# A change to a kernel

A Trainium2 kernel in raw Bass. Each change is traced through the code before it is run; then its result is given, and at the end why.

## The inputs

The reference program's inputs, by name, type and shape:

~~~text
x: float32 [50000, 64]
src: int32 [25000]
dst: int32 [25000]
edge_attr_16: float32 [25000, 16]
edge_attr_3: float32 [25000, 3]
edge_type_8: int32 [25000]
node_type_2: int32 [50000]
L0_gnn_W: float32 [4, 16, 64]
L0_gnn_W_edge: float32 [4, 16, 16]
L0_gnn_a: float32 [4, 48]
L0_gnn_ln_scale: float32 [64]
L0_gnn_ln_bias: float32 [64]
L1_gnn_We1: float32 [129, 64]
L1_gnn_be1: float32 [64]
L1_gnn_We2: float32 [64, 64]
L1_gnn_be2: float32 [64]
L1_gnn_Wa: float32 [64, 1]
L1_gnn_ba: float32 [1]
L1_gnn_Wn1: float32 [128, 64]
L1_gnn_bn1: float32 [64]
L1_gnn_Wn2: float32 [64, 64]
L1_gnn_bn2: float32 [64]
L2_gnn_W_self: float32 [64, 64]
L2_gnn_W_groups: float32 [2, 64, 64]
L3_gnn_W_self: float32 [64, 64]
L3_gnn_b_self: float32 [64]
L3_gnn_W: float32 [8, 64, 64]
L3_gnn_att_src: float32 [8, 64]
L3_gnn_att_dst: float32 [8, 64]
L3_gnn_bias: float32 [8, 64]
~~~

## The kernel

This version passes the check below. Parts that the changes do not touch are left out, as marked.

~~~python
from contextlib import ExitStack
import concourse.bass as bass
from concourse import mybir
F32 = mybir.dt.float32
BF16 = mybir.dt.bfloat16
I32 = mybir.dt.int32
ALU = mybir.AluOpType
ACT = mybir.ActivationFunctionType
AX = mybir.AxisListType
N = 50000
E = 25000
D = 64
P = 125
EJ = E // P
# ... lines 15 to 19 left out
R = 8
H = 4
HF = 16
LO = 256
HB = 98
# ... lines 25 to 28 left out
assert P * EJ == E and P * NK == N and 2 * HB * LO >= N and CH % 2 == 0 and NCH % 2 == 0
class Count:
    def __init__(self, sem):
        self.sem, self.n = sem, 0
    def up(self, ins):
        self.n += 1
        return ins.then_inc(self.sem, 1)
# ... lines 36 to 38 left out
    def __init__(self, sem, per, base=0, g=None):
        self.sem, self.per, self.base, self.n, self.g = sem, per, base, 0, g
    def up(self, ins):
        self.n += 1
        assert self.n <= self.per
        return ins.then_inc(self.sem, 1)
# ... lines 45 to 50 left out
class Graph:
    def __init__(self, nc, args, ctx):
        self.nc, self.ctx, self.a = nc, ctx, args
        self.sems, self.raised = {"waits_passed": ctx.enter_context(nc.semaphore("waits_passed"))}, []
    def sem(self, name):
        if name not in self.sems:
            self.sems[name] = self.ctx.enter_context(self.nc.semaphore(name))
        self.raised.append(self.sems[name])
        return self.sems[name]
    def once(self, name):
        return self.ctx.enter_context(self.nc.semaphore(name))
    def passed(self, eng):
        eng.sem_inc(self.sems["waits_passed"], 1)
# ... lines 64 to 71 left out
    def sb(self, name, shape, dt=F32, ctx=None):
        t = (ctx or self.ctx).enter_context(self.nc.sbuf_tensor(name, shape, dt))
        return t
    def ps(self, name, shape, dt=F32, ctx=None):
        return ctx.enter_context(self.nc.psum_tensor(name, shape, dt))
def weights(g):
    g.ident = g.sb("ident", [128, 128])
    g.identb = g.sb("identb", [128, 128], BF16)
# ... lines 80 to 100 left out
def load_and_constants(g):
# ... lines 102 to 105 left out
    with ExitStack() as ctx:
        sb = lambda n, s, d=F32: g.sb(n, s, d, ctx)
# ... lines 108 to 117 left out
        hl = sb("hl", [P, 4, EJ], I32); iot = sb("iot", [P, LO], I32)
        shift = sb("shift", [D, 128])
        ps = g.ps("prep_ps", [128, 512], F32, ctx)
        ps2 = g.ps("prep_ps2", [128, 512], F32, ctx)
        ps3 = g.ps("prep_ps3", [128, 512], F32, ctx)
        L = [0]
        PREP = 9
        with nc.Block() as block:
            @block.sync
            def _(sp):
# ... lines 128 to 144 left out
                for b, n in enumerate(("L0_gnn_ln_scale", "L0_gnn_ln_bias")):
                    load(g.lnw[:, b, :], row(a[n]).broadcast_to([P, D]))
                load(g.w1a[:, :], a["L1_gnn_We1"][0:2 * D, :])
                load(g.w1r[:, :], a["L1_gnn_We1"][2 * D:2 * D + 1, :].broadcast_to([P, D]))
# ... lines 149 to 152 left out
                load(g.ba[:, :], row(a["L1_gnn_ba"]).broadcast_to([D, 1]))
# ... lines 154 to 163 left out
                load(att3[0:D, :], a["L3_gnn_att_src"].rearrange("r f -> (r f)").rearrange("(a n) -> a n", a=1).broadcast_to([D, R * D]))
                load(att3[D:128, :], a["L3_gnn_att_dst"].rearrange("r f -> (r f)").rearrange("(a n) -> a n", a=1).broadcast_to([D, R * D]))
# ... lines 166 to 168 left out
            def _(pool):
# ... lines 170 to 173 left out
                pool_n.up(pool.iota(iot[:, :], pattern=[[1, LO]], base=0, channel_multiplier=0))
# ... lines 175 to 186 left out
            def _(v):
                def up(ins):
                    v_n.up(ins)
                v.wait_ge(pc, PREP)
                v.wait_ge(ld, L[0])
                up(v.tensor_copy(g.identb[:, :], g.ident[:, :]))
# ... lines 193 to 195 left out
                up(v.tensor_tensor(wea[:, :, :], we[:, :].unsqueeze(1).broadcast_to([D, H, HF]),
                                   abd[:, 2, :].unsqueeze(2).broadcast_to([D, H, HF]), ALU.mult))
                up(v.tensor_copy(g.wa[:, :], wacol[:, 0:1].broadcast_to([D, D])))
# ... lines 199 to 210 left out
                for s, idx in enumerate((di, si)):
                    up(v.tensor_scalar(hl[:, 2 * s, :], idx[:, :], 8, None, ALU.logical_shift_right))
                    up(v.tensor_scalar(hl[:, 2 * s + 1, :], idx[:, :], LO - 1, None, ALU.bitwise_and))
                up(v.memset(g.keys[:, :, EJ:], 0.0))
                up(v.tensor_copy(g.iota[:, :], iot[:, :]))
                up(v.tensor_copy(g.iotaf[:, :], iot[0:P, 0:R]))
                v_n.here(v)
                up(v.tensor_copy(g.keys[:, :, 0:EJ], hl[:, :, :]))
                v.wait_ge(tc, 3)
                up(v.tensor_copy(g.w0[0:D, 0:D], ps[0:D, 0:D]))
                up(v.tensor_scalar(g.w0[D:128, 0:D], ps[D:128, 0:D], -1.0, None, ALU.mult))
# ... lines 222 to 226 left out
                up(v.tensor_copy(g.n1[0:D, :], ps[0:D, 0:D]))
# ... lines 228 to 232 left out
                for h in range(H):
                    up(v.tensor_tensor(tmp[:, :, :], ea[:, :, :],
                                       wvb[:, h, :].unsqueeze(1).broadcast_to([P, EJ, 16]), ALU.mult))
# ... lines 236 to 240 left out
                up(v.tensor_tensor(g.n3[0:D, :], ps[0:D, 0:D], g.ident[0:D, 0:D], ALU.add))
# ... lines 242 to 250 left out
                up(v.tensor_copy(g.b4[:, :].rearrange("p (k d) -> p k d", k=NG),
                                 bsum[:, :].unsqueeze(1).broadcast_to([1, NG, D])))
# ... lines 253 to 255 left out
            def _(t):
# ... lines 257 to 259 left out
                t_n.up(t.transpose(ps[:, 0:D], wd[:, :, :].rearrange("p b i -> p (b i)"), g.ident[0:D, 0:D]))
# ... lines 261 to 266 left out
                t_n.up(t.transpose(ps[0:D, 0:D], ws2[:, :], g.ident[0:D, 0:D]))
                t_n.up(t.matmul(ps3[:, 0:R], shift[:, :], u3[0:D, 0:R], start=True, stop=True))
def histogram(g):
    sem = g.sem
    onehot, used, filled, zeroed = sem("hist_onehot"), sem("hist_used"), sem("hist_filled"), sem("hist_zeros")
    vc, tc = sem("base_vector"), sem("base_tensor")
    with ExitStack() as ctx:
        hi = [g.sb(f"h_hi{b}", [P, 2, 2 * HB], BF16, ctx) for b in range(2)]
        lo = [g.sb(f"h_lo{b}", [P, 2, LO], BF16, ctx) for b in range(2)]
        zero = g.sb("h_zero", [P, 512], BF16, ctx)
        incl = g.sb("incl", [HB, 2, 2, LO], F32, ctx)
        total = g.sb("row_total", [HB, 2, 2], F32, ctx)
        prev = g.sb("row_prev", [HB, 2, 2], F32, ctx)
        before = g.sb("before", [HB, HB], F32, ctx)
        cnt = [g.ps(f"count{s}", [HB, 512], F32, ctx) for s in range(2)]
        rows = g.ps("rows", [HB, 4], F32, ctx)
        with g.nc.Block() as block:
            @block.vector
            def _(v):
                v.memset(zero[:, :], 0.0).then_inc(zeroed, 1)
                v.sem_inc(used, 2)
                with v.Fori(0, EJ // 2) as i:
                    for b in range(2):
                        j = i * 2 + b
                        v.wait_ge(used, j + 1)
                        for s in range(2):
                            v.tensor_scalar(hi[b][:, s, :], g.iota[:, 0:2 * HB],
                                            g.keys[:, 2 * s, bass.ds(j, 1)], None, ALU.is_equal)
                            last = v.tensor_scalar(lo[b][:, s, :], g.iota[:, :],
                                                   g.keys[:, 2 * s + 1, bass.ds(j, 1)], None, ALU.is_equal)
                        last.then_inc(onehot, 1)
                n = Count(vc)
                n.up(v.memset(prev[:, :, :], 0.0))
                v.wait_ge(filled, 1)
                n.here(v)
                for s in range(2):
                    for h in range(2):
                        n.up(v.tensor_tensor_scan(incl[:, s, h, :], g.ones[0:HB, 0:1].broadcast_to([HB, LO]),
                                                  cnt[s][:, h * LO:(h + 1) * LO], 0.0, ALU.mult, ALU.add))
                n.here(v)
                n.up(v.tensor_copy(total[:, :, :], incl[:, :, :, LO - 1]))
                n.here(v)
                n.up(v.tensor_copy(prev[:, :, 1], total[:, :, 0]))
                v.wait_ge(tc, 1)
                for s in range(2):
                    n.up(v.tensor_tensor(g.base[:, s, :], incl[:, s, :, :].rearrange("p h l -> p (h l)"),
                                         cnt[s][:, :], ALU.subtract))
                n.here(v)
                for s in range(2):
                    for h in range(2):
                        k = 2 * s + h
                        n.up(v.tensor_scalar(g.base[:, s, h * LO:(h + 1) * LO],
                                             g.base[:, s, h * LO:(h + 1) * LO], rows[:, k:k + 1], None, ALU.add))
            @block.gpsimd
            def _(pool):
                n = Count(g.sem("before_mask"))
                n.up(pool.memset(before[:, :], 1.0))
                n.here(pool)
                n.up(pool.affine_select(out=before[:, :], in_=before[:, :], compare_op=ALU.is_gt, fill=0.0,
                                        base=0, pattern=[[1, HB]], channel_multiplier=-1))
                g.before_sem = n.sem
                n.up(pool.memset(g.strict[:, :], 1.0))
                n.here(pool)
                n.up(pool.affine_select(out=g.strict[:, :], in_=g.strict[:, :], compare_op=ALU.is_gt, fill=0.0,
                                        base=0, pattern=[[1, P]], channel_multiplier=-1))
            @block.tensor
            def _(t):
                t.wait_ge(zeroed, 1)
                for s in range(2):
                    t.matmul(cnt[s][:, :], zero[:, 0:HB], zero[:, :], start=True, stop=False,
                             skip_group_check=True)
                with t.Fori(0, EJ // 2) as i:
                    for b in range(2):
                        t.wait_ge(onehot, i * 2 + b + 1)
                        for s in range(2):
                            for h in range(2):
                                last = t.matmul(cnt[s][:, h * LO:(h + 1) * LO], hi[b][:, s, h * HB:(h + 1) * HB],
                                                lo[b][:, s, :], start=False, stop=False, skip_group_check=True)
                        last.then_inc(used, 1)
                for s in range(2):
                    last = t.matmul(cnt[s][:, :], zero[:, 0:HB], zero[:, :], start=False, stop=True,
                                    skip_group_check=True)
                last.then_inc(filled, 1)
                t.wait_ge(g.before_sem, 2)
                t.wait_ge(vc, 7)
                t.matmul(rows[:, :], before[:, :], total[:, :, :].rearrange("p s h -> p (s h)"),
                         start=True, stop=False)
                t.matmul(rows[:, :], g.ones[0:HB, 0:HB], prev[:, :, :].rearrange("p s h -> p (s h)"),
# ... lines 355 to 385 stand in the diff
        with g.nc.Block() as block:
            @block.vector
            def _(v):
# ... lines 389 to 472 stand in the diff
                            for k in range(RC):
                                pool.indirect_dma_start(
                                    out=g.sorted[s][:, :],
                                    out_offset=bass.IndirectOffsetOnAxis(ap=pidx[b][:, s, k:k + 1], axis=0),
                                    in_=stage[b][:, k, :], in_offset=None,
                                    bounds_check=E - 1, oob_is_err=False).then_inc(sent[b], 16)
                for b in range(2):
                    pool.wait_ge(sent[b], EJ * 16)
            @block.sync
            def _(sp):
                sp.wait_ge(zeroed, 2)
                with sp.Fori(0, NK // 16) as i:
                    for b in range(2):
                        k = i * 16 + 8 * b
                        sp.wait_ge(x_out[b], i * 16)
                        sp.dma_start(cp[b][:, :, 0, :], xin[:, bass.ds(k, 8), :]).then_inc(x_in[b], 16)
                    for b in range(2):
                        k = i * 16 + 8 * b
                        sp.wait_ge(x_in[b], i * 16 + 16)
                        sp.dma_start(t0[:, bass.ds(k, 8), :, :], cp[b][:, :, :, :]).then_inc(x_out[b], 16)
                for b in range(2):
                    sp.wait_ge(x_out[b], NK // 16 * 16)
def read_orders(g):
    ld, pc, vc = g.sem("orders_loaded"), g.sem("orders_pool"), g.sem("orders_vector")
    with ExitStack() as ctx:
        nxt = [g.sb(f"next{s}", [P, 1], F32, ctx) for s in range(2)]
        prv = [g.sb(f"prev{s}", [P, 1], F32, ctx) for s in range(2)]
        rec = [g.sb(f"sorted_rec{s}", [P, EJ, REC], F32, ctx) for s in range(2)]
        same = g.sb("same_next", [P, EJ], F32, ctx)
        rowf = g.sb("rowf", [P, EJ], F32, ctx)
        with g.nc.Block() as block:
            @block.gpsimd
            def _(pool):
                for s in range(2):
                    pool.memset(nxt[s][:, :], -1.0).then_inc(pc, 1)
                    pool.memset(prv[s][:, :], -1.0).then_inc(pc, 1)
            @block.sync
            def _(sp):
                sp.wait_ge(pc, 4)
                for s, f in ((0, DST), (1, SRC)):
                    flat = g.sorted[s].rearrange("(p j) r -> p j r", p=P)
                    sp.dma_start(rec[s][:, :, :], flat).then_inc(ld, 16)
                    sp.dma_start(prv[s][1:P, :], flat[0:P - 1, EJ - 1, f:f + 1],
                                 allow_slow_non_contiguous=True).then_inc(ld, 16)
                    sp.dma_start(nxt[s][0:P - 1, :], flat[1:P, 0, f:f + 1],
                                 allow_slow_non_contiguous=True).then_inc(ld, 16)
            @block.vector
            def _(v):
                n = Count(vc)
                v.wait_ge(ld, 96)
                for s, f in ((0, DST), (1, SRC)):
                    key = rec[s][:, :, f]
                    for k, e in ((0, SRC), (1, DST)):
                        n.up(v.tensor_copy(g.row1[s][:, k, :], rec[s][:, :, e]))
                        n.up(v.tensor_scalar(g.row2[s][:, k, :], rec[s][:, :, e], 2.0, None, ALU.mult))
                    n.up(v.tensor_tensor(g.cont[s][:, 1:], key[:, 1:], key[:, 0:EJ - 1], ALU.is_equal))
                    n.up(v.tensor_tensor(g.cont[s][:, 0:1], key[:, 0:1], prv[s][:, :], ALU.is_equal))
                    n.here(v)
                    n.up(v.tensor_tensor(same[:, 0:EJ - 1], key[:, 0:EJ - 1], key[:, 1:], ALU.is_equal))
                    n.up(v.tensor_tensor(same[:, EJ - 1:], key[:, EJ - 1:], nxt[s][:, :], ALU.is_equal))
                    n.up(v.tensor_scalar(rowf[:, :], key, 2.0, 1.0, ALU.mult, ALU.add))
                    n.here(v)
                    n.up(v.scalar_tensor_tensor(rowf[:, :], same[:, :], SKIP, rowf[:, :], ALU.mult, ALU.add))
                    if s == 0:
                        n.up(v.tensor_copy(g.goes_on[:, :], same[:, :]))
                    n.here(v)
                    n.up(v.tensor_copy(g.out_row[s][:, :], rowf[:, :]))
                    n.up(v.tensor_tensor_scan(g.open[s][:, :], g.cont[s][:, :], g.ones[0:P, 0:1].broadcast_to([P, EJ]),
                                              1.0, ALU.mult, ALU.mult))
                    n.here(v)
                n.up(v.tensor_copy(g.etype[:, :], rec[0][:, :, TYPE]))
                n.up(v.tensor_copy(g.radial[:, :], rec[1][:, :, RADIAL]))
                n.up(v.tensor_copy(g.attn[:, :, :], rec[0][:, :, ATT:ATT + H].rearrange("p j h -> p h j")))
                n.here(v)
def gather(pool, g, name, rows, table, i, b, c, idx, dst, free, ready, n, sides, width=D):
    pool.wait_ge(free, c + 1)
    g.passed(pool)
    for k in range(sides):
        n.up(pool.tensor_copy(idx[:, k, :], rows[:, k, bass.ds(c * G, G)]))
    n.here(pool, i)
    for t in range(G):
        for k in range(sides):
            pool.indirect_dma_start(out=dst[:, t, k * width:(k + 1) * width], out_offset=None, in_=table,
                                    in_offset=bass.IndirectOffsetOnAxis(ap=idx[:, k, t:t + 1], axis=0),
                                    bounds_check=2 * N - 1 if table is not g.x_rows else N - 1,
                                    oob_is_err=False).then_inc(ready[b], 16)
def edges(g, layer):
    sem = lambda n: g.sem(f"{n}_e")
    row_free, row_ready, copied = sem("rows_free"), [g.once(f"rows_ready{b}_e{layer}") for b in range(2)], sem("idx_copied")
    turned, turned_out, turned_free = sem("turned"), sem("turned_out"), sem("turned_free")
# ... lines 563 to 565 left out
    with ExitStack() as ctx:
        sb = lambda n, s, d=F32: g.sb(f"{n}_e{layer}", s, d, ctx)
        ps = lambda n, s, d=F32: g.ps(f"{n}_e{layer}", s, d, ctx)
# ... lines 569 to 571 left out
        tp = [ps(f"tp{b}", [128, G * P]) for b in range(2)]
        src_rows = (g.row1 if layer == 0 else g.row2)[order]
        table = {0: g.x_rows, 1: g.tab[1], 3: g.tab[3]}.get(layer)
        if layer == 0:
            W = D + 2 * H
            out = [ps(f"out{b}", [P, G, W]) for b in range(2)]
        if layer == 1:
            out = [ps(f"out{b}", [P, G, D]) for b in range(2)]
            h_ps = [ps(f"h{k}", [D, G * P]) for k in range(3)]
# ... lines 581 to 584 left out
        if layer == 2:
            lrow = [sb(f"lrow{b}", [P, G, g.LW]) for b in range(2)]
            pick = sb("pick", [P, 2, G])
            out = [ps(f"out{b}", [P, G, D]) for b in range(2)]
            masked, picked = sem("masked"), sem("picked")
        if layer == 3:
            hr = [ps(f"hr{b}", [P, R * D]) for b in range(2)]
            sc = [ps(f"sc{b}", [P, G, 2 * R]) for b in range(2)]
# ... lines 593 to 596 left out
        with g.nc.Block() as block:
            @block.gpsimd
            def _(pool):
                n = LoopCount(copied, 2 * sides, g=g)
                with pool.Fori(0, CH // 2) as i:
# ... lines 602 to 607 left out
            def _(t):
                if layer != 2:
                    t.sem_inc(row_free, 2)
                t.sem_inc(turned_free, 2)
                with t.Fori(0, CH // 2) as i:
                    for b in range(2):
                        c = i * 2 + b
                        if layer == 2:
                            t.wait_ge(masked, c + 1)
                        else:
                            t.wait_ge(row_ready[b], i * (32 * G) + 32 * G)
                        for k in range(G):
                            last = t.transpose(tp[b][:, k * P:(k + 1) * P], rows[b][:, k, :], g.ident[0:P, 0:P])
                        last.then_inc(turned, 1)
                        if layer != 2:
                            t.wait_ge(turned, c + 1)
                            t.sem_inc(row_free, 1)
                        t.wait_ge(turned_out, c + 1)
                        if layer == 0:
                            t.wait_ge(made_free, c + 1)
                            for k in range(G):
                                last = t.matmul(out[b][:, k, :], xt[b][:, k * P:(k + 1) * P], g.w0[:, :],
                                                start=True, stop=True)
                            last.then_inc(made, 1)
                            t.wait_ge(made, c + 1)
                            t.sem_inc(turned_free, 1)
                        if layer == 1:
# ... lines 635 to 639 left out
                            t.sem_inc(turned_free, 1)
# ... lines 641 to 648 left out
                            for k in range(G):
                                last = t.transpose(out[b][:, k, :], msg[:, k * P:(k + 1) * P], g.ident[0:D, 0:D])
                            last.then_inc(made, 1)
                        if layer == 2:
                            t.wait_ge(made_free, c + 1)
                            for k in range(G):
                                last = t.matmul(out[b][:, k, :], xt[b][:, k * P:(k + 1) * P], g.wg[:, :],
                                                start=True, stop=True)
                            last.then_inc(made, 1)
                            t.wait_ge(made, c + 1)
                            t.sem_inc(turned_free, 1)
                        if layer == 3:
                            t.wait_ge(made_free, c + 1)
                            for k in range(G):
                                last = t.matmul(sc[b][:, k, :], xt[b][:, k * P:(k + 1) * P], g.w3s[:, :],
                                                start=True, stop=True)
                            last.then_inc(made, 1)
# ... lines 666 to 670 left out
                            t.sem_inc(turned_free, 1)
            @block.scalar
            def _(a):
                with a.Fori(0, CH // 2) as i:
                    for b in range(2):
                        c = i * 2 + b
                        a.wait_ge(turned, c + 1)
                        a.wait_ge(turned_free, c + 1)
                        a.activation(xt[b][:, :], tp[b][:, :], ACT.Copy).then_inc(turned_out, 1)
# ... lines 680 to 687 left out
            def _(v):
                v.sem_inc(made_free, 2)
                if layer == 2:
                    v.sem_inc(row_free, 2)
                if layer == 3:
                    v.sem_inc(hr_free, 2)
# ... lines 694 to 696 left out
                with v.Fori(0, CH // 2) as i:
                    for b in range(2):
                        c = i * 2 + b
                        at = bass.ds(c * G, G)
                        if layer == 1:
                            v.tensor_tensor(diag[b][:, :, :], g.ident[0:P, 0:P].unsqueeze(1).broadcast_to([P, G, P]),
                                            g.radial[:, at].unsqueeze(2).broadcast_to([P, G, P]), ALU.mult
# ... lines 704 to 707 left out
                        if layer == 2:
                            v.wait_ge(row_ready[b], i * (16 * G) + 16 * G)
                            v.wait_ge(turned, c)
                            for k in range(2):
                                n.up(v.tensor_scalar(pick[:, k, :], lrow[b][:, :, D], float(k), None, ALU.is_equal))
                            n.here(v, i)
                            for k in range(2):
                                last = v.tensor_tensor(rows[b][:, :, k * D:(k + 1) * D], lrow[b][:, :, 0:D],
                                                       pick[:, k, :].unsqueeze(2).broadcast_to([P, G, D]), ALU.mult)
                            last.then_inc(masked, 1)
                            v.wait_ge(masked, c + 1)
                            v.sem_inc(row_free, 1)
# ... lines 720 to 726 left out
                        if layer == 3:
                            n.up(v.tensor_tensor(pick[b][:, :, :], g.iotaf[:, 0:R].unsqueeze(1).broadcast_to([P, G, R]),
                                                 g.etype[:, at].unsqueeze(2).broadcast_to([P, G, R]), ALU.is_equal))
                            n.here(v, i)
                            for k in range(2):
                                last = v.tensor_tensor(psc[:, k, :, :], sc[b][:, :, k * R:(k + 1) * R],
                                                       pick[b][:, :, :], ALU.mult)
                            n.up(last)
                            n.here(v, i)
                            v.sem_inc(made_free, 1)
                            n.up(v.tensor_reduce(g.score[:, 0:2, at], psc[:, :, :, :], AX.X, ALU.add))
                            for k in range(G):
                                v.wait_ge(hr_ready, c * G + k + 1)
                                n.up(v.tensor_tensor(prod[k % 2][:, :].rearrange("p (r f) -> p r f", r=R),
                                                     hr[k % 2][:, :].rearrange("p (r f) -> p r f", r=R),
                                                     pick[b][:, k, :].unsqueeze(2).broadcast_to([P, R, D]),
                                                     ALU.mult))
                                n.here(v, i)
                                v.sem_inc(hr_free, 1)
                                n.up(v.tensor_reduce(g.val[:, bass.ds(c * G + k, 1), :].rearrange("p a f -> p (a f)"),
# ... lines 747 to 749 left out
def carry_on(eng, n, turned, g, k, A, B, C, out, a_sb, row, a_ps, b_ps, c_ps, op0, op1, init, back=False):
    n.here(eng)
    g.carries.append(n.n)
    eng.wait_ge(turned, 2 * k + 1)
# ... lines 754 to 762 left out
    eng.wait_ge(turned, 2 * k + 2)
    n.up(eng.tensor_copy(out, c_ps[0:P, 0:C]))
    n.here(eng)
def turn_carries(t, g, vec, turned, sizes, A, B, row, a_ps, b_ps, c_ps):
    for k, (C, back) in enumerate(sizes):
        t.wait_ge(vec, g.carries[2 * k])
        t.transpose(a_ps[0:C, 0:P], A[:, 0:C], g.ident[0:P, 0:P])
        t.transpose(b_ps[0:C, 0:P], B[:, 0:C], g.ident[0:P, 0:P]).then_inc(turned, 1)
        t.wait_ge(vec, g.carries[2 * k + 1])
        off = 1 if back else 0
        t.transpose(c_ps[0:P, 0:C], row[0:C, off:off + P], g.ident[0:C, 0:C]).then_inc(turned, 1)
def segments(g, layer):
# ... lines 775 to 777 left out
    BC = lambda ap, *s: ap.broadcast_to(list(s))
    with ExitStack() as ctx:
        sb = lambda n, s, d=F32: g.sb(f"{n}_m{layer}", s, d, ctx)
        A, B, a_sb, row = sb("A", [P, D]), sb("B", [P, D]), sb("a_sb", [D, P]), sb("row", [D, P + 1])
        a_ps, b_ps, c_ps = [g.ps(f"{n}_m{layer}", [128, 128], F32, ctx) for n in ("a_ps", "b_ps", "c_ps")]
# ... lines 783 to 790 left out
        if layer == 3:
            C = R
            mask, neg, y = sb("mask", [P, R, EJ]), sb("neg", [P, R, EJ]), sb("y", [P, R, EJ])
# ... lines 794 to 801 left out
        with g.nc.Block() as block:
            @block.vector
            def _(v):
# ... lines 805 to 809 left out
                def up(ins):
                    n.up(ins)
                    n.here(v)
# ... lines 813 to 817 left out
                if layer == 0:
# ... lines 819 to 840 left out
                    up(v.tensor_tensor(fac[:, :, :], fac[:, :, :], BC(cont[:, :].unsqueeze(1), P, H, EJ), ALU.mult))
                    up(v.tensor_tensor(d[:, :, :], wself[:, :, :], BC(first[:, :].unsqueeze(1), P, H, EJ), ALU.mult))
# ... lines 843 to 854 left out
                    for h in range(H):
                        part = g.val[:, :, h * HF:(h + 1) * HF]
                        up(v.tensor_tensor(part, part, BC(w[:, h, :].unsqueeze(2), P, EJ, HF), ALU.mult))
                if layer == 3:
# ... lines 859 to 861 left out
                    up(v.tensor_tensor(mask[:, :, :], BC(g.iotaf[:, 0:R].unsqueeze(2), P, R, EJ),
                                       BC(g.etype[:, :].unsqueeze(1), P, R, EJ), ALU.is_equal))
                    up(v.tensor_scalar(neg[:, :, :], mask[:, :, :], 1.0, BIG, ALU.subtract, ALU.mult))
                    up(v.tensor_tensor(y[:, :, :], mask[:, :, :], BC(sel[:, :].unsqueeze(1), P, R, EJ), ALU.mult))
# ... lines 866 to 871 left out
                    def to_all_edges():
                        up(v.tensor_tensor(f[:, :, :], f[:, :, :], BC(ends[:, :].unsqueeze(1), P, R, EJ), ALU.mult))
# ... lines 874 to 882 left out
                        up(v.tensor_tensor(y[:, :, :], y[:, :, :], mask[:, :, :], ALU.mult))
# ... lines 884 to 897 left out
                    up(v.tensor_tensor(y[:, :, :], mask[:, :, :], BC(w[:, :].unsqueeze(1), P, R, EJ), ALU.mult))
# ... lines 899 to 910 left out
                    up(v.tensor_tensor(g.val[:, :, :], g.val[:, :, :], BC(w[:, :].unsqueeze(2), P, EJ, D), ALU.mult))
                flat = g.val[:, :, :].rearrange("p j f -> p f j")
                if layer == 0:
                    for h in range(H):
                        with v.Fori(0, HF) as k:
                            col = flat[:, bass.ds(k + h * HF, 1), :].rearrange("p a j -> p (a j)")
                            v.tensor_tensor_scan(col, fac[:, h, :], col, 0.0, ALU.mult, ALU.add).then_inc(scans, 1)
                else:
                    with v.Fori(0, D) as k:
                        col = flat[:, bass.ds(k, 1), :].rearrange("p a j -> p (a j)")
# ... lines 921 to 930 left out
            def _(a):
                if layer == 0:
                    a.wait_ge(vec, g.exp_in)
                    for x in (fac, w, wself):
                        last = a.activation(x[:, :, :], x[:, :, :], ACT.Exp)
                    last.then_inc(sca, 1)
                if layer == 3:
                    a.wait_ge(vec, g.exp_in)
                    for x in (w, es):
                        last = a.activation(x[:, :], x[:, :], ACT.Exp)
                    last.then_inc(sca, 1)
# ... lines 942 to 944 left out
def scatter(g, layer):
# ... lines 946 to 949 left out
    with ExitStack() as ctx:
        stage = [g.sb(f"stage{b}_s{layer}", [P, G, D], F32, ctx) for b in range(2)]
        idx = [g.sb(f"idx{b}_s{layer}", [P, G], I32, ctx) for b in range(2)]
        with g.nc.Block() as block:
            @block.vector
            def _(v):
                n = LoopCount(step, 2 * (3 if layer == 0 else 2))
                with v.Fori(0, CH // 2) as i:
                    for b in range(2):
                        c = i * 2 + b
                        at = bass.ds(c * G, G)
                        v.wait_ge(sent[b], i * (16 * G))
                        if layer == 0:
                            for h in range(H):
                                f = slice(h * HF, (h + 1) * HF)
                                last = v.tensor_tensor(stage[b][:, :, f],
                                                       g.carry[:, f].unsqueeze(1).broadcast_to([P, G, HF]),
                                                       g.reach[:, h, at].unsqueeze(2).broadcast_to([P, G, HF]), ALU.mult)
                            n.up(last)
                        else:
                            n.up(v.tensor_tensor(stage[b][:, :, :], g.carry[:, :].unsqueeze(1).broadcast_to([P, G, D]),
                                                 opn[:, at].unsqueeze(2).broadcast_to([P, G, D]), ALU.mult))
# ... lines 972 to 974 left out
                        if layer == 0:
                            for h in range(H):
                                f = slice(h * HF, (h + 1) * HF)
                                last = v.tensor_tensor(stage[b][:, :, f], stage[b][:, :, f],
                                                       g.rz[:, h, at].unsqueeze(2).broadcast_to([P, G, HF]), ALU.mult)
                            n.up(last)
                            n.here(v, i)
                        v.sem_inc(staged, 1)
            @block.gpsimd
            def _(pool):
                n = LoopCount(copied, 2, g=g)
                with pool.Fori(0, CH // 2) as i:
                    for b in range(2):
# ... lines 988 to 990 left out
                        n.up(pool.tensor_copy(idx[b][:, :], g.out_row[order][:, bass.ds(c * G, G)]))
# ... lines 992 to 994 left out
                        for k in range(G):
                            pool.indirect_dma_start(out=g.tab[layer],
                                                    out_offset=bass.IndirectOffsetOnAxis(ap=idx[b][:, k:k + 1], axis=0),
# ... lines 998 to 1001 left out
def nodes(g, layer):
    sem = lambda n: g.sem(f"{n}_n")
    row_in, row_free, turned, turned_out = [sem(f"in{b}") for b in range(2)], sem("free"), sem("turned"), sem("turned_out")
    made, made_free, step, sca, pst = sem("made"), sem("made_free"), sem("steps"), sem("squares"), sem("pool")
    y_done, sent = sem("y_done"), [g.once(f"sent{b}_n{layer}") for b in range(2)]
    zeroed, relu_done = sem("zeroed"), sem("relu_done")
    norms = 2 if layer == 0 else 1
    HG = NG // 2
    with ExitStack() as ctx:
        sb = lambda n, s, d=F32: g.sb(f"{n}_n{layer}", s, d, ctx)
        ps = lambda n, s, d=F32: g.ps(f"{n}_n{layer}", s, d, ctx)
        rows = [sb(f"rows{b}", [P, NG, 2 * D]) for b in range(2)]
        xt = [sb(f"xt{k}", [128, HG * P]) for k in range(2)]
        tp = [ps(f"tp{k}", [128, HG * P]) for k in range(2)]
        out = [ps(f"out{b}", [P, NG, D]) for b in range(2)]
# ... lines 1017 to 1021 left out
        if layer == 1:
            h_ps = [ps(f"h{k}", [D, HG * P]) for k in range(2)]
# ... lines 1024 to 1028 left out
        src = g.tab[layer].rearrange("(p k t) d -> p k (t d)", p=P, t=2)
        if layer < 3:
            dst = g.tab[layer + 1].rearrange("(p k t) d -> p k t d", p=P, t=2)
        else:
            dst = g.out.rearrange("(p k) d -> p k d", p=P)
        with g.nc.Block() as block:
            @block.sync
            def _(sp):
                with sp.Fori(0, NCH // 2) as i:
                    for b in range(2):
                        sp.wait_ge(row_free, i * 2 + b + 1)
                        sp.dma_start(rows[b][:, :, :], src[:, bass.ds((i * 2 + b) * NG, NG), :]).then_inc(row_in[b], 16)
            @block.tensor
            def _(t):
                if layer == 1:
                    t.wait_ge(one_row, 2)
                with t.Fori(0, NCH // 2) as i:
                    for b in range(2):
                        c = i * 2 + b
                        t.wait_ge(row_in[b], i * 16 + 16)
                        for k in range(2):
                            for j in range(HG):
                                last = t.transpose(tp[k][:, j * P:(j + 1) * P], rows[b][:, k * HG + j, :],
                                                   g.ident[0:P, 0:P])
                            last.then_inc(turned, 1)
                        if layer == 1:
                            for k in range(2):
                                t.wait_ge(turned_out, c * 2 + k + 1)
# ... lines 1057 to 1059 left out
                        for k in range(2):
                            if layer == 1:
                                t.wait_ge(hidden_out, c * 2 + k + 1)
                            else:
                                t.wait_ge(turned_out, c * 2 + k + 1)
                            for j in range(HG):
                                o = out[b][:, k * HG + j, :]
                                e0 = slice(j * P, (j + 1) * P)
                                if layer == 1:
                                    t.matmul(o, h_sb[k][:, e0], g.wn2[:, :], start=True, stop=False)
                                    last = t.matmul(o, xt[k][0:D, e0], g.ident[0:D, 0:D], start=False, stop=True)
                                elif layer == 3:
                                    t.matmul(o, g.ones[0:1, 0:P], g.b4[:, 0:D], start=True, stop=False)
                                    last = t.matmul(o, xt[k][:, e0], rhs[:, :], start=False, stop=True)
                                else:
                                    last = t.matmul(o, xt[k][:, e0], rhs[:, :], start=True, stop=True)
                        last.then_inc(made, 1)
            @block.scalar
            def _(a):
                with a.Fori(0, NCH // 2) as i:
                    for b in range(2):
                        c = i * 2 + b
                        for k in range(2):
                            a.wait_ge(turned, c * 2 + k + 1)
                            a.wait_ge(made, c)
                            a.activation(xt[k][:, :], tp[k][:, :], ACT.Copy).then_inc(turned_out, 1)
# ... lines 1086 to 1100 left out
            def _(v):
                v.sem_inc(row_free, 2)
                v.sem_inc(made_free, 2)
# ... lines 1104 to 1109 left out
                def norm(i, c, x, k, b):
# ... lines 1111 to 1113 left out
                    n.up(v.tensor_tensor(cd[:, :, :], x, st[:, 1, :].unsqueeze(2).broadcast_to(B3), ALU.add))
# ... lines 1115 to 1117 left out
                with v.Fori(0, NCH // 2) as i:
                    for b in range(2):
                        c = i * 2 + b
                        v.wait_ge(made, c + 1)
                        if layer == 0:
# ... lines 1123 to 1126 left out
                            v.sem_inc(made_free, 1)
                            norm(i, c, u[:, :, :], 0, b)
                            v.wait_ge(y_done, c * 2 + 1)
                            n.up(v.tensor_tensor(u[:, :, :], y[b][:, :, 0, :],
                                                 g.lnw[:, 0, :].unsqueeze(1).broadcast_to(B3), ALU.mult)); n.here(v, i)
                            n.up(v.tensor_tensor(u[:, :, :], u[:, :, :],
                                                 g.lnw[:, 1, :].unsqueeze(1).broadcast_to(B3), ALU.add)); n.here(v, i)
                            v.wait_ge(turned, c * 2 + 2)
                            n.up(v.tensor_tensor(u[:, :, :], u[:, :, :], rows[b][:, :, 0:D], ALU.add))
                            n.here(v, i)
                            v.sem_inc(row_free, 1)
                            norm(i, c, u[:, :, :], 1, b)
                        else:
                            norm(i, c, out[b][:, :, :], 0, b)
                            v.wait_ge(turned, c * 2 + 2)
                            v.sem_inc(made_free, 1)
                            v.sem_inc(row_free, 1)
            @block.gpsimd
            def _(pool):
                m = Count(zeroed)
# ... lines 1147 to 1153 left out
                with pool.Fori(0, NCH // 2) as i:
                    for b in range(2):
                        c = i * 2 + b
                        for k in range(norms):
# ... lines 1158 to 1164 left out
                            pool.tensor_tensor(y[b][:, :, 0, :], cd[:, :, :],
                                               rs[:, :].unsqueeze(2).broadcast_to([P, NG, D]), ALU.mult
# ... lines 1167 to 1169 left out
                        if layer == 1:
# ... lines 1171 to 1173 left out
                            pool.tensor_copy(lab[b][:, :, D:D + 1], g.label[:, bass.ds(c * NG, NG)].unsqueeze(2)
# ... lines 1175 to 1177 left out
                            pool.dma_start(g.labelled.rearrange("(p k) d -> p k d", p=P)[:, bass.ds(c * NG, NG), :],
                                           lab[b][:, :, :]).then_inc(lab_sent[b], 16)
                        if layer < 3:
                            pool.dma_start(dst[:, bass.ds(c * NG, NG), :, :], y[b][:, :, :, :]).then_inc(sent[b], 16)
                        else:
                            pool.dma_start(dst[:, bass.ds(c * NG, NG), :], y[b][:, :, 0, :]).then_inc(sent[b], 16)
# ... lines 1184 to 1187 left out
def build(nc, args, out, tables, labelled, sorted_, layers=4):
    with ExitStack() as ctx:
        g = Graph(nc, args, ctx)
        g.x_rows, g.out, g.tab, g.labelled, g.sorted = args["x"], out, tables, labelled, sorted_
# ... lines 1192 to 1203 left out
        with ExitStack() as sorting:
            g.rec = g.sb("rec", [P, EJ, REC], F32, sorting)
            g.keys = g.sb("keys", [P, 4, EJ + 1], F32, sorting)
            g.iota = g.sb("iota", [P, LO], BF16, sorting)
            g.base = g.sb("base", [HB, 2, 2 * LO], F32, sorting)
            g.strict = g.sb("strict", [P, P], F32, sorting)
# ... lines 1210 to 1239 left out
~~~

## The check

Each version is built for the chip and then run in the instruction-level simulator with its race detector on. The run must end, and the outputs must be finite and agree with the reference within bounds. A version can fail by a data race, a semaphore race, a deadlock, NaN or inf, wrong values, a read of memory that it has not written, or a refusal by the build. The simulator fills memory that was never written with NaN and refuses most reads of bytes that still belong to an earlier tile.

## Change 1, to the kernel above

~~~diff
--- before.py
+++ after.py
@@ -355,31 +355,29 @@
                          start=False, stop=True).then_inc(tc, 1)
 def rank_and_scatter(g):
     sem = g.sem
-    onehot, counted = sem("rank_onehot"), sem("rank_counted")
-    turned, turned_out = [sem(f"rank_turned{s}") for s in range(2)], [sem(f"rank_turned_out{s}") for s in range(2)]
-    same, masked = [sem(f"rank_same{s}") for s in range(2)], [sem(f"rank_masked{s}") for s in range(2)]
-    table_up, table_out = [sem(f"table_up{s}") for s in range(2)], [sem(f"table_out{s}") for s in range(2)]
-    looked, placed = [sem(f"rank_looked{s}") for s in range(2)], sem("rank_placed")
-    summed = sem("rank_summed")
+    two = lambda n: [sem(f"{n}{s}") for s in range(2)]
+    onehot, placed, summed = sem("rank_onehot"), sem("rank_placed"), sem("rank_summed")
+    turned, turned_out, same, masked = two("rank_turned"), two("rank_turned_out"), two("rank_same"), two("rank_masked")
+    table_up, table_out, looked = two("table_up"), two("table_out"), two("rank_looked")
     staged, sent = sem("rank_staged"), [g.once(f"rank_sent{b}") for b in range(2)]
-    x_in, x_out, zeroed = [sem(f"x_in{b}") for b in range(2)], [sem(f"x_out{b}") for b in range(2)], sem("cp_zero")
+    x_in, x_out, zeroed = two("x_in"), two("x_out"), sem("cp_zero")
     RC = 4
     with ExitStack() as ctx:
         hi = [g.sb(f"r_hi{b}", [P, 2, 2 * HB], BF16, ctx) for b in range(2)]
         lo = [g.sb(f"r_lo{b}", [P, 2, LO], BF16, ctx) for b in range(2)]
-        hit = [g.sb(f"hi_t{s}", [HB, 2, P], F32, ctx) for s in range(2)]
+        hit = [[g.sb(f"hi_t{s}{b}", [HB, 2, P], F32, ctx) for b in range(2)] for s in range(2)]
         hitb = [g.sb(f"hi_tb{s}", [HB, 2, P], BF16, ctx) for s in range(2)]
-        tab = [g.sb(f"tab_sb{s}", [HB, 512], F32, ctx) for s in range(2)]
+        tab = [[g.sb(f"tab_sb{s}{b}", [HB, 512], F32, ctx) for b in range(2)] for s in range(2)]
         eq = [g.sb(f"eq{s}", [P, P], BF16, ctx) for s in range(2)]
         junk = g.sb("rank_junk", [P, LO], F32, ctx)
-        one = g.sb("one_place", [P, 2], F32, ctx)
-        place = g.sb("place", [P, 2, EJ], F32, ctx)
+        one = g.sb("one_place", [P, 2, 2], F32, ctx)
+        place = g.sb("place", [P, EJ, 2], F32, ctx)
         pidx = [g.sb(f"pidx{b}", [P, 2, RC], I32, ctx) for b in range(2)]
         stage = [g.sb(f"rstage{b}", [P, RC, REC], F32, ctx) for b in range(2)]
         cp = [g.sb(f"cp{b}", [P, 8, 2, D], F32, ctx) for b in range(2)]
-        t_ps = [g.ps(f"hit_ps{s}", [HB, 2, 128], BF16, ctx) for s in range(2)]
-        e_ps = [g.ps(f"eq_ps{s}", [P, P], F32, ctx) for s in range(2)]
-        l_ps = [g.ps(f"look_ps{s}", [P, LO], F32, ctx) for s in range(2)]
+        t_ps = g.ps("hit_ps", [HB, 2, 2, 128], BF16, ctx)
+        e_ps = g.ps("eq_ps", [P, 2, P], F32, ctx)
+        l_ps = [[g.ps(f"look_ps{s}{b}", [P, LO], F32, ctx) for b in range(2)] for s in range(2)]
         tab_ps = [g.ps(f"tab_ps{s}", [HB, 512], F32, ctx) for s in range(2)]
         xin = g.a["x"].rearrange("(p k) d -> p k d", p=P)
         t0 = g.tab[0].rearrange("(p k t) d -> p k t d", p=P, t=2)
@@ -389,84 +387,112 @@
                 n = Count(zeroed)
                 n.up(v.memset(cp[0][:, :, 1, :], 0.0))
                 n.up(v.memset(cp[1][:, :, 1, :], 0.0))
-                v.sem_inc(counted, 2)
+                v.sem_inc(placed, 2)
+                def onehots(b, j):
+                    for s in range(2):
+                        v.tensor_scalar(hi[b][:, s, :], g.iota[:, 0:2 * HB],
+                                        g.keys[:, 2 * s, bass.ds(j, 1)], None, ALU.is_equal)
+                        v.tensor_scalar(lo[b][:, s, :], g.iota[:, :],
+                                        g.keys[:, 2 * s + 1, bass.ds(j, 1)], None, ALU.is_equal
+                                        ).then_inc(onehot, 1)
+                def mask(s):
+                    v.tensor_tensor(eq[s][:, :], e_ps[:, s, :], g.strict[:, :], ALU.mult).then_inc(masked[s], 1)
+                onehots(0, 0)
+                for s in range(2):
+                    v.wait_ge(same[s], 1)
+                    mask(s)
                 with v.Fori(0, EJ // 2) as i:
                     for b in range(2):
                         j = i * 2 + b
-                        v.wait_ge(counted, j + 1)
-                        for s in range(2):
-                            v.tensor_scalar(hi[b][:, s, :], g.iota[:, 0:2 * HB],
-                                            g.keys[:, 2 * s, bass.ds(j, 1)], None, ALU.is_equal)
-                            v.tensor_scalar(lo[b][:, s, :], g.iota[:, :],
-                                            g.keys[:, 2 * s + 1, bass.ds(j, 1)], None, ALU.is_equal
-                                            ).then_inc(onehot, 1)
-                        for s in range(2):
-                            v.wait_ge(same[s], j + 1)
-                            v.tensor_tensor(eq[s][:, :], e_ps[s][:, :], g.strict[:, :], ALU.mult
-                                            ).then_inc(masked[s], 1)
                         for s in range(2):
                             v.wait_ge(looked[s], j + 1)
-                            v.wait_ge(placed, j * 2 + s)
-                            v.tensor_tensor_reduce(junk[:, :], l_ps[s][:, :], lo[b][:, s, :], 1.0, 0.0,
-                                                   ALU.mult, ALU.add, one[:, s:s + 1]).then_inc(summed, 1)
+                        onehots(1 - b, j + 1)
+                        for s in range(2):
+                            v.wait_ge(looked[s], j + 2)
+                            v.tensor_tensor_reduce(junk[:, :], l_ps[s][b][:, :], lo[b][:, s, :], 1.0, 0.0,
+                                                   ALU.mult, ALU.add, one[:, b, s:s + 1]).then_inc(summed, 1)
                             v.wait_ge(summed, j * 2 + s + 1)
-                            v.tensor_copy(place[:, s, bass.ds(j, 1)], one[:, s:s + 1]).then_inc(placed, 1)
+                        v.tensor_copy(place[:, bass.ds(j, 1), :], one[:, b, :].unsqueeze(1)).then_inc(placed, 1)
+                        for s in range(2):
+                            v.wait_ge(same[s], j + 2)
+                            mask(s)
             @block.tensor
             def _(t):
                 for s in range(2):
                     t.matmul(tab_ps[s][:, :], g.ident[0:HB, 0:HB], g.base[:, s, :], start=True, stop=False,
                              skip_group_check=True).then_inc(table_up[s], 1)
+                    t.sem_inc(looked[s], 1)
+                def turn(s, b):
+                    t.transpose(t_ps[:, s, 0, 0:P], hi[b][:, s, 0:HB], g.identb[0:P, 0:P])
+                    t.transpose(t_ps[:, s, 1, 0:P], hi[b][:, s, HB:2 * HB], g.identb[0:P, 0:P]
+                                ).then_inc(turned[s], 1)
+                def match(s):
+                    t.matmul(e_ps[:, s, :], hitb[s][:, 0, :], hitb[s][:, 0, :], start=True, stop=False)
+                    t.matmul(e_ps[:, s, :], hitb[s][:, 1, :], hitb[s][:, 1, :], start=False, stop=True
+                             ).then_inc(same[s], 1)
+                for s in range(2):
+                    t.wait_ge(onehot, s + 1)
+                    turn(s, 0)
+                for s in range(2):
+                    t.wait_ge(turned_out[s], 2)
+                    match(s)
                 with t.Fori(0, EJ // 2) as i:
                     for b in range(2):
                         j = i * 2 + b
                         for s in range(2):
-                            t.wait_ge(onehot, j * 2 + s + 1)
-                            t.transpose(t_ps[s][:, 0, 0:P], hi[b][:, s, 0:HB], g.identb[0:P, 0:P])
-                            t.transpose(t_ps[s][:, 1, 0:P], hi[b][:, s, HB:2 * HB], g.identb[0:P, 0:P]
-                                        ).then_inc(turned[s], 1)
-                        for s in range(2):
-                            t.wait_ge(turned_out[s], j * 2 + 2)
-                            t.matmul(e_ps[s][:, :], hitb[s][:, 0, :], hitb[s][:, 0, :], start=True, stop=False)
-                            t.matmul(e_ps[s][:, :], hitb[s][:, 1, :], hitb[s][:, 1, :], start=False, stop=True
-                                     ).then_inc(same[s], 1)
-                        for s in range(2):
                             t.wait_ge(table_out[s], j + 1)
-                            t.wait_ge(placed, j * 2)
-                            t.matmul(l_ps[s][:, :], hit[s][:, 0, :], tab[s][:, 0:LO], start=True, stop=False)
-                            t.matmul(l_ps[s][:, :], hit[s][:, 1, :], tab[s][:, LO:], start=False, stop=False)
                             for h in range(2):
                                 last = t.matmul(tab_ps[s][:, h * LO:(h + 1) * LO],
                                                 hi[b][:, s, h * HB:(h + 1) * HB], lo[b][:, s, :],
                                                 start=False, stop=False, skip_group_check=True)
                             last.then_inc(table_up[s], 1)
                         for s in range(2):
+                            t.wait_ge(onehot, j * 2 + s + 3)
+                            turn(s, 1 - b)
+                        t.wait_ge(placed, j + 1)
+                        for s in range(2):
+                            t.matmul(l_ps[s][b][:, :], hit[s][b][:, 0, :], tab[s][b][:, 0:LO], start=True, stop=False)
+                            t.matmul(l_ps[s][b][:, :], hit[s][b][:, 1, :], tab[s][b][:, LO:], start=False, stop=False)
                             t.wait_ge(masked[s], j + 1)
-                            last = t.matmul(l_ps[s][:, :], eq[s][:, :], lo[b][:, s, :], start=False, stop=True)
-                            last.then_inc(looked[s], 1)
-                        t.wait_ge(placed, j * 2 + 2)
-                        t.sem_inc(counted, 1)
+                            t.matmul(l_ps[s][b][:, :], eq[s][:, :], lo[b][:, s, :], start=False, stop=True
+                                     ).then_inc(looked[s], 1)
+                        for s in range(2):
+                            t.wait_ge(turned_out[s], j * 2 + 4)
+                            match(s)
             @block.scalar
             def _(a):
-                with a.Fori(0, EJ) as j:
-                    for s in range(2):
-                        a.wait_ge(turned[s], j + 1)
-                        a.wait_ge(table_up[s], j + 1)
-                        a.activation(hit[s][:, :, :], t_ps[s][:, :, 0:P], ACT.Copy).then_inc(turned_out[s], 1)
-                        a.activation(hitb[s][:, :, :], t_ps[s][:, :, 0:P], ACT.Copy).then_inc(turned_out[s], 1)
-                    for s in range(2):
-                        a.activation(tab[s][:, :], tab_ps[s][:, :], ACT.Copy).then_inc(table_out[s], 1)
+                def copy_turned(s, b):
+                    a.activation(hit[s][b][:, :, :], t_ps[:, s, :, 0:P], ACT.Copy).then_inc(turned_out[s], 1)
+                    a.activation(hitb[s][:, :, :], t_ps[:, s, :, 0:P], ACT.Copy).then_inc(turned_out[s], 1)
+                def copy_table(s, b):
+                    a.activation(tab[s][b][:, :], tab_ps[s][:, :], ACT.Copy).then_inc(table_out[s], 1)
+                for s in range(2):
+                    a.wait_ge(table_up[s], 1)
+                    copy_table(s, 0)
+                    a.wait_ge(turned[s], 1)
+                    copy_turned(s, 0)
+                with a.Fori(0, EJ // 2) as i:
+                    for b in range(2):
+                        j = i * 2 + b
+                        for s in range(2):
+                            a.wait_ge(table_up[s], j + 2)
+                            a.wait_ge(looked[s], j + 1)
+                            copy_table(s, 1 - b)
+                        for s in range(2):
+                            a.wait_ge(turned[s], j + 2)
+                            copy_turned(s, 1 - b)
             @block.gpsimd
             def _(pool):
                 n = LoopCount(staged, 6, g=g)
                 with pool.Fori(0, EJ // (2 * RC)) as i:
                     for b in range(2):
                         c = i * 2 + b
-                        pool.wait_ge(placed, c * (2 * RC) + 2 * RC)
+                        pool.wait_ge(placed, c * RC + (RC + 2))
                         g.passed(pool)
                         pool.wait_ge(sent[b], i * (32 * RC))
                         g.passed(pool)
                         for s in range(2):
-                            n.up(pool.tensor_copy(pidx[b][:, s, :], place[:, s, bass.ds(c * RC, RC)]))
+                            n.up(pool.tensor_copy(pidx[b][:, s, :], place[:, bass.ds(c * RC, RC), s]))
                         n.up(pool.tensor_copy(stage[b][:, :, :], g.rec[:, bass.ds(c * RC, RC), :]))
                         n.here(pool, i)
                         for s in range(2):
~~~

### Trace

1. Hunks, all in `rank_and_scatter`.
- Declarations: `counted` is removed. `hit` and `tab` double by `b`. `one` becomes [P,2,2] and `place` [P,EJ,2]. `t_ps` becomes one PSUM tensor [HB,2,2,128] bf16, `e_ps` one tensor [P,2,P] f32, `l_ps` four tensors; `tab_ps` stays at two.
- Vector: `placed` is seeded with 2, and a prologue `onehots(0,0)` and `mask` is added. The loop builds one-hots for j+1, reduces, and makes one `placed` increment per j.
- Tensor: `looked[s]` is seeded with 1, with a prologue `turn` and `match`. The loop order is table update, turn, look, match.
- Scalar: a prologue and a loop over `copy_table` and `copy_turned`.
- Pool: a new `placed` threshold and transposed `place` indexing.

2. PSUM space. `t_ps` holds 2·2·128·2 = 1024 B and `e_ps` 2·125·4 = 1000 B per partition. Each `l_ps` is 1024 B and each `tab_ps` 2048 B. At one bank per tensor the total is 1+1+4+2 = 8 banks, exactly the number available. Packed tighter, it is smaller. In both placements the two s halves of `t_ps` lie within 1 KiB, and so do those of `e_ps`, where before each s had its own tensor.

3. Is `t_ps` touched by two engines at once in the prologue? The tensor engine runs, for s = 0 then 1, `t.wait_ge(onehot, s + 1)` and `turn(s, 0)`.
- `turn(0,0)` writes `t_ps[:, 0, ...]` and raises `turned[0]` to 1.
- `turn(1,0)` needs only `onehot >= 2`, which the vector prologue gives with no dependence on the scalar engine. It writes `t_ps[:, 1, ...]`, bytes 512 to 1023, partitions 0 to 97.
- The scalar engine runs, for s = 0, `a.wait_ge(table_up[0], 1)`, `copy_table(0, 0)`, `a.wait_ge(turned[0], 1)`, `copy_turned(0, 0)`. That reads `t_ps[:, 0, :, 0:P]`, bytes 0 to 511, on the same partitions.
- The read waits on `turned[0]` alone, so nothing places it after `turn(1,0)`. `turn(1,0)` has no wait on `turned_out[0]`, so nothing places it after the read.

The Trainium skill, "PSUM — Partial Sum Buffer", states that two engines on one bank and quadrant collide even at disjoint columns, and that guarding must go by bank rather than by address. A 1 KiB tensor starting on a bank boundary has both halves in one bank. The TensorE write and the ScalarE read are therefore an unordered pair on one bank.

4. The same pair in the loop, j = 0, b = 0. Tensor: `wait_ge(onehot, 3)`, `turn(0,1)`, which makes `turned[0]` 2; then `wait_ge(onehot, 4)`, `turn(1,1)`. Scalar: `a.wait_ge(turned[0], 2)`, `copy_turned(0,1)`. Its earlier waits are `table_up >= 2` and `looked >= 1`, both raised before the turns. The read of half 0 is again free against the write of half 1. At j = 100 the values are `turned[0] >= 102` and `onehot >= 204`, with the same gap, so the conflict recurs on all 200 trips.

5. `e_ps`. `match(0)` raises `same[0]`. The vector engine does `v.wait_ge(same[0], 1)` and `mask(0)`, reading `e_ps[:, 0, :]`. Meanwhile tensor does `wait_ge(turned_out[1], 2)` and `match(1)`, writing `e_ps[:, 1, :]` with `start=True`. No wait on `masked[0]` stands before `match(1)`; in the loop the wait is `masked[s] >= j+1`, which covers only the previous mask. This is a second unordered pair, VectorE read against TensorE write, in one bank on partitions 0 to 124. On the written-bits: group 0 is finished before group 1 starts, and a start clears bits, not data, so accumulation itself is sound.

6. Address-level reuse of `t_ps` and `hitb`. `turn(s,1-b)` at j overwrites what the previous `copy_turned` read. The previous `match` sat behind `turned_out[s] >= 2(j-1)+4 = 2j+2`, or 2 in the prologue, which counts both copies. That wait closes it. `hitb[s]` is rewritten after `turned[s] >= j+2`. That increment comes from a transpose issued after the previous `match`, and matmuls complete in program order on TensorE, transposes being matmuls.

7. `hi` and `lo`. `onehots(1-b, j+1)` overwrites the buffer of j-1.
- `looked[s]` is 1 plus the finished looks, so `looked >= j+1` means looks 0 to j-1 are done, and with them the earlier table update and turn. That covers the tensor readers.
- At j = 0 the seed meets the wait, and buffer 1 is fresh.
- The vector reader is the reduce of j-1, followed by its `summed` wait.
- At j = 199, `keys[:, ., 200]` is column EJ of a tensor with EJ+1 columns, written by `v.memset(g.keys[:, :, EJ:], 0.0)`. In bounds and written.

8. Tables. `copy_table(s,1-b)` at j waits `table_up >= j+2` (seed matmul plus updates 0 to j) and `looked >= j+1`, which frees `tab[s][1-b]`. Update j waits `table_out >= j+1`, so the copy that excludes row j is finished first. Look j reads `tab[s][b]` behind that same wait and `hit[s][b]` behind the earlier `turned_out` wait. The ranks come out as before. Bank sharing cannot arise inside `tab_ps[s]`, where these waits alternate the two engines.

9. `placed` and `l_ps`. `placed` is 2 plus the copies. `t.wait_ge(placed, j + 1)` means copies 0 to j-2 are done, so the reduce that read `l_ps[s][b]` at j-2 is done. Pool at c = 0 needs 6, that is 4 copies for columns 0 to 3. At c = 49 it needs 202, all 200 copies. `one[:, b, :]` is read after `summed >= 2j+2`. It is rewritten at j+2, after `looked >= j+4`; look j+2 sat behind `placed >= j+3`, which includes copy j, so the overwrite is ordered.

10. `eq` and the other side of `e_ps`. `mask(s)` at j waits `same >= j+2`; that match follows look j on TensorE, so `eq[s]` is free. `match(s)` at j follows `masked[s] >= j+1`, so the same half of `e_ps` is free. `junk` is written by successive reduces with a `summed` wait between them.

11. Progress. Final counts: `onehot` 402 against a last wait of 2·199+1+3 = 402; `turned` 201 against 201; `turned_out` 402 against 402; `same` 201 against 201; `looked` 201 against 201; `table_up` 201 against 201. At j = 0 the chain is update, one-hots, turn, look, reduce, copy_turned, match, mask, and each wait is fed by an earlier link. No cycle appears. The seeds `t.sem_inc(looked[s], 1)` and `v.sem_inc(placed, 2)` are issued ahead of their own engine's later increments. How `sem` resets names between phases is left out.

12. Weighing. Space fits, counts balance, indices are in bounds and address-level hazards are closed. What remains are two bank-level pairs with no ordering on any schedule: the scalar read of `t_ps[:, 0]` against `turn(1, ·)`, met first in the prologue, and the vector read of `e_ps[:, 0]` against `match(1)`. Both come from merging per-s tensors into one bank. The forecast is a data race in the form of a PSUM bank conflict on `hit_ps`, with `eq_ps` next.

Verdict before the run: it fails with a data race (chance of passing: 14 in 100).

### Result

The version failed with a data race.

~~~text
PsumBankConflict: PSUM bank conflict (core 0): Activation READ(hit_ps) and the earlier PE WRITE(hit_ps) both use PSUM bank 0, partitions 0-31, and nothing orders them: the earlier instruction is PE instruction #818 and engine Activation is only synchronized with PE instructions through #816.
Prior Instruction I-493 :  PE Matmult out=[dt.bfloat16@hit_ps_set+384:[[512, 98], [1, 125]]] in=[dt.bfloat16@identb_set:[[128, 125], [1, 125]], dt.bfloat16@r_hi0_set+294:[[392, 125], [1, 98]]] start_tensor_calc=True stop_tensor_calc=True is_transpose=True tile_size=(128, 128) tile_position=(0, 0)  update:S[rank_turned1]++1
Current Instruction I-584 : ACT Activation wait:S[rank_turned0]>=1 out=[dt.float32@hi_t00_set:[[250, 98], [1, 250]]] in=[dt.bfloat16@hit_ps_set:[[512, 98], [128, 2], [1, 125]], 0, 1, 0] func=ActivationFunctionType.Copy  update:S[rank_turned_out0]++1
~~~

## Trying a fix

Step 3 found it: #818 is `turn(1, 0)`, writing `hit_ps`; the Activation read, waiting on `rank_turned0` alone, is ordered only through #816. Steps 4 and 5 name the loop and `e_ps` twins. Each reader must wait for both halves; that keeps the merged tensors within eight banks.

~~~diff
--- before.py
+++ after.py
@@ -401,4 +401,5 @@
                 for s in range(2):
                     v.wait_ge(same[s], 1)
+                for s in range(2):
                     mask(s)
                 with v.Fori(0, EJ // 2) as i:
@@ -416,4 +417,5 @@
                         for s in range(2):
                             v.wait_ge(same[s], j + 2)
+                        for s in range(2):
                             mask(s)
             @block.tensor
@@ -471,4 +473,5 @@
                     copy_table(s, 0)
                     a.wait_ge(turned[s], 1)
+                for s in range(2):
                     copy_turned(s, 0)
                 with a.Fori(0, EJ // 2) as i:
@@ -481,4 +484,5 @@
                         for s in range(2):
                             a.wait_ge(turned[s], j + 2)
+                        for s in range(2):
                             copy_turned(s, 1 - b)
             @block.gpsimd
~~~

Both turns now precede either copy, and both matches precede either mask. The next turns already follow both `turned_out` waits, and the next matches both `masked` waits, so each bank alternates between its two engines. No count or space changes. Deadlock is unlikely: the second turn needs only one-hots, and the second match only copies released by both turns. The remaining risk is a hidden fault elsewhere in the longer pipeline. Chance of passing: 90 in 100.

The patched version passed the check.

The passing run confirms that the patched order satisfies the check, on `hit_ps` and on `eq_ps`, though it was not run on a chip. The patch cures the fault by making each reader wait for both halves. It gives up the overlap of one half's copy or mask with the other half's turn or match. The mask hunks answer a pair that no run reported, and no hunk was tested alone. No further place of this kind shows in the printed lines.

## Why change 1 failed

The rule comes from the Trainium skill, "PSUM — Partial Sum Buffer": two engines must not access one bank and quadrant at once, whatever the columns. In the original kernel each s had its own PSUM tensor, and its pass with the same pairs unordered implies that the two lay in different banks, so a semaphore per s was enough; after the merge it covers only half of what shares the bank.

By that skill page, accesses that overlap on a chip raise `PSUM_COLLISION` (the run completes with status 1004) and the reader mostly gets wrong data; this was not run on a chip.

The trace in hindsight. Step 3 decided it, and the pair it named is the pair in the message.

Steps 2 and 3 left open how the builder places PSUM tensors. The message settles that `hit_ps` starts at bank 0, so its 1024 B lie in that bank, and the run reaching the simulator settles that the eight tensors fit. The failing run did not reach the `e_ps` conflict of step 5 or the loop conflict of step 4; the patched version orders both and passes. Step 11 said that how semaphores are reset between phases is left out.

To carry over. When separate PSUM tensors are merged into one to free banks, check every pair of one engine's access to one part and another engine's access to another part. Accesses by two different engines to one bank and quadrant, two reads included, must be ordered whatever their columns, by a wait on either side.
